# A change to a kernel

A Trainium2 kernel in Tile for eight cores. Each change is traced through the code before it is run; then its result is given, and at the end why.

## The inputs

From the reference program:

~~~python
kernel_name = 'mk_seq_preln_d1_jaxref_r2_0fa339'
~~~

The reference program's inputs, by name, type and shape, before any split over the cores:

~~~text
L0_attn_x: bfloat16 [2, 4096, 512]
L0_attn_ln_gamma: bfloat16 [512]
L0_attn_ln_beta: bfloat16 [512]
L0_attn_W_in: bfloat16 [2048, 512]
L0_attn_conv_w: bfloat16 [1024, 1, 4]
L0_attn_conv_b: bfloat16 [1024]
L0_attn_A_log: bfloat16 [1024, 16]
L0_attn_D_param: bfloat16 [1024]
L0_attn_W_xproj: bfloat16 [33, 1024]
L0_attn_W_dt: bfloat16 [1024, 33]
L0_attn_b_dt: bfloat16 [1024]
L0_attn_W_out: bfloat16 [512, 1024]
L0_ffn_cond: bfloat16 [4, 2048, 256]
L0_ffn_mask: bfloat16 [4, 2048]
L0_ffn_W_shared: bfloat16 [512, 512]
L0_ffn_W_expert: bfloat16 [512, 512]
L0_ffn_W_gate: bfloat16 [512, 7]
L0_ffn_bias: bfloat16 [512]
~~~

## The kernel

This version passes the check below. Parts that the changes do not touch are left out, as marked.

~~~python
from concourse import mybir
import concourse.bass as bass
DT = mybir.dt
ALU = mybir.AluOpType
ACTF = mybir.ActivationFunctionType
AX = mybir.AxisListType
BF = DT.bfloat16
FP = DT.float32
T = 512
NCH = 8
NS = 16
EPS = 1e-5
LIMIT = 9.9
def input_shard_spec():
    return {}
def clamped_layer(tc, ins, out):
    import contextlib
    nc = tc.nc
    V, S, G, PE = nc.vector, nc.scalar, nc.gpsimd, nc.tensor
    x_in = ins["L0_attn_x"]
    xpd = nc.dram_tensor("clamp_xp", [128, 33], FP)
    with contextlib.ExitStack() as es:
        cp = es.enter_context(tc.tile_pool(name="c_const", bufs=1))
        wk = es.enter_context(tc.tile_pool(name="c_wk", bufs=1))
        pm = es.enter_context(tc.psum_pool(name="c_ps", bufs=3))
        def load(shape, src, name):
            t = cp.tile(shape, BF, name=name)
            nc.sync.dma_start(out=t[:], in_=src)
            return t
        def f32(t, shape, name):
            r = cp.tile(shape, FP, name=name)
            V.tensor_copy(out=r[:], in_=t[:])
            return r
        idf = cp.tile([128, 128], FP, name="c_idf")
        G.memset(idf[:], 1.0)
        G.affine_select(out=idf[:], in_=idf[:], pattern=[[-1, 128]], compare_op=ALU.is_equal,
                        fill=0.0, base=0, channel_multiplier=1)
        ident = cp.tile([128, 128], BF, name="c_ident")
        V.tensor_copy(out=ident[:], in_=idf[:])
        mhalf = cp.tile([128, 1], FP, name="c_mhalf")
# ... lines 41 to 49 left out
        fb = load([128, 512], ins["L0_ffn_bias"][:].partition_broadcast(128), "c_fb")
        A = cp.tile([128, 8, NS], FP, name="c_A")
        S.activation(A[:], al[:], ACTF.Exp)
        V.tensor_scalar(out=A[:], in0=A[:], scalar1=-1.0, scalar2=None, op0=ALU.mult)
        iA = cp.tile([128, 8, NS], FP, name="c_iA")
        V.tensor_scalar(out=iA[:], in0=A[:], scalar1=1e-8, scalar2=None, op0=ALU.add)
        V.reciprocal(out=iA[:], in_=iA[:])
        def transposed(nm, src, rows, cols, name):
# ... lines 58 to 60 left out
            nat = wk.tile([p, nr, cols], BF, name=f"{name}_n", tag="c_nat")
            nc.sync.dma_start(out=nat[:], in_=src.rearrange("(j p) k -> p j k", p=p))
            t = cp.tile([pk, nk, rows], BF, name=name)
            for k in range(nk):
                for j in range(nr):
                    tp = pm.tile([pk, p], BF, name="c_tp", tag="c_tp")
# ... lines 67 to 70 left out
        woT = transposed("out", ins["L0_attn_W_out"][:], 512, 1024, "c_woT")
        wsT = transposed("sh", ins["L0_ffn_W_shared"][:], 512, 512, "c_wsT")
# ... lines 73 to 75 left out
        h = cp.tile([128, 8, NS], FP, name="c_h")
        xpre = cp.tile([128, 8, 131], FP, name="c_xpre")
        def rows_of(ps_shape, lhs, rhs, n, name):
            ps = pm.tile(ps_shape, FP, name=name, tag="c_mm")
            for k in range(n):
                PE.matmul(ps[:], lhsT=lhs(k), rhs=rhs(k), start=(k == 0), stop=(k == n - 1))
            return ps
        def norm(src, dst, sc, off):
            bst = wk.tile([128, 6], FP, name="c_bst")
            V.bn_stats(out=bst[:], in_=src[:])
            mv = wk.tile([128, 2], FP, name="c_mv")
            V.bn_aggr(out=mv[:], in_=bst[:])
            rs = wk.tile([128, 1], FP, name="c_rs")
            V.tensor_scalar(out=rs[:], in0=mv[:, 1:2], scalar1=sc, scalar2=off, op0=ALU.mult, op1=ALU.add)
            G.tensor_tensor(out=rs[:], in0=rs[:], in1=mhalf[:], op=ALU.pow)
            V.tensor_scalar(out=dst[:], in0=src[:], scalar1=mv[:, 0:1], scalar2=rs[:, 0:1], op0=ALU.subtract, op1=ALU.mult)
        def tile_of_tokens(bb, t0):
            xt = wk.tile([128, 512], BF, name="c_xt")
            nc.sync.dma_start(out=xt[:], in_=x_in[bb, bass.ds(t0, 128), :])
            xn = wk.tile([128, 512], BF, name="c_xn")
            norm(xt, xn, 1.0 + EPS, EPS * EPS)
            xnT = wk.tile([128, 4, 128], BF, name="c_xnT")
            for k in range(4):
                tp = pm.tile([128, 128], BF, name="c_tp", tag="c_tp")
# ... lines 100 to 102 left out
            zs = wk.tile([128, 8, 128], FP, name="c_zs")
# ... lines 104 to 109 left out
            acc = wk.tile([128, 8, 128], FP, name="c_acc")
# ... lines 111 to 116 left out
            xs = wk.tile([128, 8, 128], BF, name="c_xs")
            S.activation(xs[:], acc[:], ACTF.Silu)
            ps = rows_of([128, 33], lambda k: xs[:, k, :], lambda k: wxT[:, k, :], 8, "c_px")
            xp = wk.tile([128, 33], FP, name="c_xp")
            V.tensor_copy(out=xp[:], in_=ps[:])
            nc.sync.dma_start(out=xpd[:], in_=xp[:])
            bc = wk.tile([128, 128, 33], FP, name="c_bc")
# ... lines 124 to 126 left out
            xpb = wk.tile([33, 128], BF, name="c_xpb")
            V.tensor_copy(out=xpb[:], in_=ps[:])
            dtt = wk.tile([128, 8, 128], FP, name="c_dt")
# ... lines 130 to 133 left out
            y = wk.tile([128, 8, 128], FP, name="c_y")
            W = 16
            for t1 in range(0, 128, W):
                ts = slice(t1, t1 + W)
                a = wk.tile([128, W, 8, NS], FP, name="c_a", bufs=2)
                v = wk.tile([128, W, 8, NS], FP, name="c_v", bufs=2)
                def over(t):
                    return t.unsqueeze(2).to_broadcast([128, W, NS])
                def state(t):
                    return t.unsqueeze(1).to_broadcast([128, W, NS])
# ... lines 144 to 159 left out
            yz = wk.tile([128, 8, 128], BF, name="c_yz")
# ... lines 161 to 165 left out
            x2 = wk.tile([128, 512], FP, name="c_x2")
            V.tensor_tensor(out=x2[:], in0=ps[:], in1=xt[:], op=ALU.add)
            xf = wk.tile([128, 512], BF, name="c_xf")
            norm(x2, xf, 1.0, EPS)
            xfT = wk.tile([128, 4, 128], BF, name="c_xfT")
            for k in range(4):
                tp = pm.tile([128, 128], BF, name="c_tp", tag="c_tp")
# ... lines 173 to 175 left out
            lg = wk.tile([128, 8], FP, name="c_lg")
            V.memset(lg[:], -3.0e38)
            V.tensor_copy(out=lg[:, 0:7], in_=ps[:])
            m8 = wk.tile([128, 8], FP, name="c_m8")
            V.max(out=m8[:], in_=lg[:])
            nm = wk.tile([128, 1], FP, name="c_nm")
            V.tensor_scalar(out=nm[:], in0=m8[:, 0:1], scalar1=-1.0, scalar2=None, op0=ALU.mult)
            e2 = wk.tile([128, 2], FP, name="c_e2")
            S.activation(e2[:], m8[:, 0:2], ACTF.Exp, bias=nm[:])
            den = wk.tile([128, 1], FP, name="c_den")
# ... lines 186 to 188 left out
            ws = wk.tile([128, 1], FP, name="c_ws")
# ... lines 190 to 194 left out
            ot = wk.tile([128, 512], BF, name="c_ot")
# ... lines 196 to 202 left out
def kernel(tc, ins, outs):
    nc = tc.nc
    V, S, G, PE = nc.vector, nc.scalar, nc.gpsimd, nc.tensor
# ... lines 206 to 210 left out
    xgd = [nc.dram_tensor(f"xgd{c}", [8, 128, 512], BF) for c in range(NCH)]
    cd = [nc.dram_tensor(f"cd{c}", [NS, T], BF) for c in range(NCH)]
    og = [nc.dram_tensor(f"og{c}", [8, 128, 512], BF) for c in range(NCH)]
    import contextlib
    fp = tc.tile_pool(name="flag", bufs=1)
    es0 = contextlib.ExitStack()
    flag = es0.enter_context(fp).tile([1, 1], DT.int32, name="flag")
    with contextlib.ExitStack() as es:
        cp = es.enter_context(tc.tile_pool(name="const", bufs=1))
        pers = es.enter_context(tc.tile_pool(name="pers", bufs=1))
        wk = es.enter_context(tc.tile_pool(name="wk", bufs=2))
        sm = es.enter_context(tc.tile_pool(name="sm", bufs=4))
        ap_ = es.enter_context(tc.tile_pool(name="ap", bufs=10))
        gp = es.enter_context(tc.tile_pool(name="gp", bufs=3))
        psw = es.enter_context(tc.psum_pool(name="psw", bufs=3))
        psy = es.enter_context(tc.psum_pool(name="psy", bufs=2))
        psm = es.enter_context(tc.psum_pool(name="psm", bufs=3))
        rvd = [nc.dram_tensor(f"rvd{c}", [128, 8, 256], BF) for c in range(NCH - 1)]
        flags = pers.tile([1, 8, 1], FP, name="flags")
        rlast = pers.tile([128, 8, 256], BF, name="rlast")
        recv = rvd + [rlast]
        xpd = [nc.dram_tensor(f"xpd{c}", [8, 32, T], BF) for c in range(NCH)]
        xpe = [nc.dram_tensor(f"xpe{c}", [8, 1, T], BF) for c in range(NCH)]
        es.enter_context(tc.manual_schedule(engines={mybir.EngineType.PE, mybir.EngineType.Activation,
                                                     mybir.EngineType.DVE, mybir.EngineType.Pool}))
        x0 = [wk.tile([128, 512], BF, name="x0", tag="xt", bufs=4) for j in range(4)]
        win = wk.tile([128, 4, 512], BF, name="win", tag="wnat", bufs=1)
# ... lines 238 to 242 left out
        def load(shape, src, name, eng=None, dt=BF):
            t = cp.tile(shape, dt, name=name)
            (eng or nc.sync).dma_start(out=t[:], in_=src)
            return t
        def own(nm):
            return ins[nm][bass.ds(q * 256, 256)]
        al = load([128, 2, NS], own("L0_attn_A_log").rearrange("(m p) n -> p m n", p=128), "al", nc.scalar)
        xown = [None] * 3
        for c in (1, 2):
            xown[c] = cp.tile([128, 512], BF, name=f"xown{c}")
# ... lines 253 to 257 left out
        wxp = cp.tile([33, 256], BF, name="wxp")
# ... lines 259 to 264 left out
        wout = load([128, 4, 256], ins["L0_attn_W_out"][:, bass.ds(q * 256, 256)].rearrange("(j p) d -> p j d", p=128), "wout")
        wg = load([128, 4, 7], ins["L0_ffn_W_gate"][:].rearrange("(k p) e -> p k e", p=128), "wg")
        fb = load([1, 512], ins["L0_ffn_bias"][:].rearrange("(o f) -> o f", o=1), "fb")
        idf = cp.tile([128, 128], FP, name="idf")
        ident = cp.tile([128, 128], BF, name="ident")
        G.memset(idf[:], 1.0)
        G.affine_select(out=idf[:], in_=idf[:], pattern=[[-1, 128]], compare_op=ALU.is_equal,
                        fill=0.0, base=0, channel_multiplier=1)
        mhalf = cp.tile([128, 4], FP, name="mhalf")
        V.memset(mhalf[:], -0.5)
        lgs = cp.tile([128, 8], FP, name="lgs")
        V.memset(lgs[:], -3.0e38)
        mone = cp.tile([128, 1], FP, name="mone")
        V.memset(mone[:], -1.0)
        ones1 = cp.tile([1, 128], BF, name="ones1")
        V.memset(ones1[:], 1.0)
        dmat = cp.tile([128, 65], BF, name="dmat")
        V.memset(dmat[:], 0.0)
        V.tensor_copy(out=ident[:], in_=idf[:])
# ... lines 284 to 287 left out
        hm = cp.tile([128, 2], FP, name="hm")
        V.tensor_reduce(out=hm[:], in_=idf[:].rearrange("p (h r) -> p h r", h=2), axis=AX.X, op=ALU.add)
        drep = cp.tile([128, 65, NS], BF, name="drep")
        def ln_tiles(xts, res):
            n = len(xts)
            mv = sm.tile([128, 4, 2], FP, name="mv")
            for i, xt in enumerate(xts):
                bst = sm.tile([128, 6], FP, name="bst")
                V.bn_stats(out=bst[:], in_=xt[:])
                V.bn_aggr(out=mv[:, i, :], in_=bst[:])
            vv = sm.tile([128, 4], FP, name="vv")
            V.tensor_scalar(out=vv[:, 0:n], in0=mv[:, 0:n, 1], scalar1=1.0 + EPS, scalar2=EPS * EPS,
                            op0=ALU.mult, op1=ALU.add)
            rs = sm.tile([128, 4], FP, name="rs")
            G.tensor_tensor(out=rs[:, 0:n], in0=vv[:, 0:n], in1=mhalf[:, 0:n], op=ALU.pow)
            yield
            for i, xt in enumerate(xts):
                xn = wk.tile([128, 512], BF, name="xn")
                V.tensor_scalar(out=xn[:], in0=xt[:], scalar1=mv[:, i, 0:1], scalar2=rs[:, i:i + 1],
                                op0=ALU.subtract, op1=ALU.mult)
                tp = psm.tile([128, 4, 128], BF, name="tp", tag="mm")
# ... lines 309 to 312 left out
        def f32(src, shape, name):
            t = cp.tile(shape, FP, name=name)
            V.tensor_copy(out=t[:], in_=src)
            return t
        A = cp.tile([128, 2, NS], FP, name="A")
        iA = cp.tile([128, 2, NS], FP, name="iA")
        Am = cp.tile([128, 2, NS], FP, name="Am")
        xm = pers.tile([128, NCH, 4], FP, name="xm")
        bTs = [pers.tile([128, 4, NS], BF, name=f"bT{c}") for c in range(NCH)]
        iAb = cp.tile([128, 2, NS], BF, name="iAb")
        iAr = cp.tile([128, 2, NS], FP, name="iAr")
        wt = cp.tile([128, 4, 4, 128], BF, name="wt")
        biasx = cp.tile([128, 4], FP, name="biasx")
        cdg = cp.tile([128, 2, 4, 128], BF, name="cdg")
        idg = cp.tile([128, 2, NS, 128], BF, name="idg")
        wxT = cp.tile([128, 2, 33], BF, name="wxT")
        sel = cp.tile([128, 32], BF, name="sel")
        selF = cp.tile([128, 32], FP, name="selF")
        wdBC = cp.tile([128, 2, 128], BF, name="wdBC")
        wd0 = cp.tile([4, 2, 128], BF, name="wd0")
        iAT = cp.tile([NS, 2, 128], BF, name="iAT")
        def prep_in():
            bps = psy.tile([128, 4], FP, name="bps", tag="yp0", bufs=1)
            for k in range(4):
                tp = psm.tile([128, 4, 128], BF, name="tp", tag="mm")
                for m in range(4):
                    PE.transpose(out=tp[:, m, :], in_=win[:, m, k * 128:(k + 1) * 128], identity=ident[:])
                wraw = wk.tile([128, 4, 128], BF, name="wraw", tag="ot", bufs=2)
# ... lines 341 to 347 left out
        def prep_conv():
            for m in range(2):
                for k in range(4):
                    V.tensor_scalar(out=cdg[:, m, k, :], in0=ident[:], scalar1=cwf[:, m, k:k + 1], scalar2=None, op0=ALU.mult)
            tp = psm.tile([128, 2, 34], BF, name="tpx", tag="mm")
            for m in range(2):
                PE.transpose(out=tp[:, m, 0:33], in_=wxp[:, m * 128:(m + 1) * 128], identity=ident[0:33, 0:33])
            V.tensor_copy(out=wxT[:], in_=tp[:, :, 0:33])
        def prep_A():
            S.activation(A[:], al[:], ACTF.Exp)
            V.tensor_scalar(out=A[:], in0=A[:], scalar1=-1.0, scalar2=None, op0=ALU.mult)
            V.tensor_scalar(out=iA[:], in0=A[:], scalar1=1e-8, scalar2=None, op0=ALU.add)
            V.reciprocal(out=iA[:], in_=iA[:])
            V.tensor_scalar(out=Am[:], in0=A[:], scalar1=0.001, scalar2=None, op0=ALU.mult)
            V.tensor_copy(out=iAb[:], in_=iA[:])
            V.tensor_copy(out=iAr[:], in_=iAb[:])
        def prep_x():
            V.tensor_reduce(out=selF[:], in_=idf[:].rearrange("p (r n) -> p n r", n=32), axis=AX.X, op=ALU.add)
            V.tensor_copy(out=sel[:], in_=selF[:])
            rp = wk.tile([128, 2, 132], BF, name="rep", bufs=1)
# ... lines 368 to 371 left out
            for wid, src, dst in ((128, lambda m: rp[:, m, 0:128], wdBC), (4, lambda m: rp[:, m, 128:132], wd0),
                                  (NS, lambda m: iAb[:, m, :], iAT)):
                tp = psm.tile([wid, 2, 128], BF, name="tpw", tag="mm")
# ... lines 375 to 377 left out
        woT = cp.tile([128, 2, 512], BF, name="woT")
        wsT = cp.tile([128, 4, 512], BF, name="wsT")
        weT = cp.tile([128, 4, 512], BF, name="weT")
        carry = [cp.tile([128, NS], BF, name=f"carry{m}") for m in range(2)]
        def late_weights():
            for m in range(2):
                for n in range(NS):
                    G.tensor_scalar(out=idg[:, m, n, :], in0=ident[:], scalar1=iAr[:, m, n:n + 1], scalar2=None, op0=ALU.mult)
        def ffn_weights():
            yield 0
            for i, (nm, dst) in enumerate((("L0_ffn_W_shared", wsT), ("L0_ffn_W_expert", weT))):
                src = wk.tile([128, 4, 512], BF, name="wffn", tag="wnat", bufs=1)
                nc.sync.dma_start(out=src[:], in_=ins[nm][:].rearrange("(j p) k -> p j k", p=128))
                yield 32 + i * 9
                for k in range(4):
                    tp = psm.tile([128, 4, 128], BF, name="tp", tag="mm")
                    for j in range(4):
                        PE.transpose(out=tp[:, j, :], in_=src[:, j, k * 128:(k + 1) * 128], identity=ident[:])
                    yield 33 + i * 9 + k
                    S.copy(dst[:, k, :], tp[:].rearrange("p a b -> p (a b)"))
            for m in range(2):
                tp = psm.tile([128, 4, 128], BF, name="tp", tag="mm")
                for j in range(4):
                    PE.transpose(out=tp[:, j, :], in_=wout[:, j, m * 128:(m + 1) * 128], identity=ident[:])
                yield 45 + m
                S.copy(woT[:, m, :], tp[:].rearrange("p a b -> p (a b)"))
        cc = es.enter_context(tc.collective(
            replica_groups=[list(range(8))],
            shared_outs=[t[:] for t in recv + xgd[1:] + xpd + xpe + og + [flags]], sems=4 * NCH + 1))
        sems = cc.sems
        st = [dict() for _ in range(NCH)]
        hold = [False]
        def fe0(c):
# ... lines 411 to 413 left out
            else:
                xt = wk.tile([128, 512], BF, name="xt", tag="xt", bufs=4)
                nc.sync.dma_start(out=xt[:], in_=x_in[bass.ds(b, 1), bass.ds(q * 128 + c * T, 128), :].rearrange("o p f -> (o p) f"))
            yield 4
            mv = sm.tile([128, 2], FP, name="mv1")
            bst = sm.tile([128, 6], FP, name="bst")
# ... lines 420 to 423 left out
            vv = sm.tile([128, 1], FP, name="vv1")
            V.tensor_scalar(out=vv[:], in0=mv[:, 1:2], scalar1=1.0 + EPS, scalar2=EPS * EPS, op0=ALU.mult, op1=ALU.add)
            rs = sm.tile([128, 1], FP, name="rs1")
            G.tensor_tensor(out=rs[:], in0=vv[:], in1=mhalf[:, 0:1], op=ALU.pow)
            yield 12
            xn = wk.tile([128, 512], BF, name="xn")
            V.tensor_scalar(out=xn[:], in0=xt[:], scalar1=mv[:, 0:1], scalar2=rs[:, 0:1], op0=ALU.subtract, op1=ALU.mult)
            yield 13
            tp = psm.tile([128, 4, 128], BF, name="tp", tag="mm")
# ... lines 433 to 435 left out
            snd = wk.tile([128, 512], BF, name="xsnd", bufs=1)
# ... lines 437 to 440 left out
            xnT = wk.tile([128, 4, 4, 128], BF, name="xnT", bufs=2)
# ... lines 442 to 444 left out
        def in_proj_x(c, f=None):
# ... lines 446 to 448 left out
            xpre = wk.tile([128, 2, T + 3], BF, name="xpre", bufs=2)
# ... lines 450 to 454 left out
            for m in range(2):
                ps = psm.tile([128, T], FP, name="ps_in", tag="mm")
# ... lines 457 to 464 left out
        def pre_x(c, fn=ACTF.Identity):
            d = st[c]
            yield 6
            xs = wk.tile([128, 2, T], BF, name="xs", bufs=3)
            d["xs"] = xs
            for m in range(2):
                ps = psm.tile([128, T], FP, name="ps_cv", tag="mm")
                for k in range(4):
                    PE.matmul(ps[:], lhsT=cdg[:, m, k, :], rhs=d["xpre"][:, m, k:k + T], start=(k == 0), stop=(k == 3))
                    if k == 1:
                        yield 2 * m + 7
                yield 2 * m + 8
                S.activation(xs[:, m, :], ps[:], fn, bias=cbf[:, m:m + 1])
        def pre_z(c, fn=ACTF.Identity):
            d = st[c]
            yield 10
            zs = wk.tile([128, 2, T], BF, name="zs", bufs=4)
            d["zs"] = zs
            for m in range(2):
                ps = psm.tile([128, T], FP, name="ps_z", tag="mm")
                for k in range(4):
                    PE.matmul(ps[:], lhsT=wt[:, k, 2 + m, :], rhs=d["xnT"][:, :, k, :], start=(k == 0), stop=(k == 3))
                    if k == 1:
                        yield 2 * m + 11
                yield 2 * m + 12
                S.activation(zs[:, m, :], ps[:], fn, bias=biasx[:, 2 + m:3 + m])
        def pre_dt(c, fn=ACTF.Identity):
            d = st[c]
            yield 14
            dtt = wk.tile([128, 2, T], FP, name="dtt")
            d["dt"] = dtt
            g, gD = d["g"]
            for m in range(2):
                ps = psm.tile([128, T], FP, name="ps_dt", tag="mm")
                PE.matmul(ps[:], lhsT=wdBC[:, m, :], rhs=g[:], start=True, stop=False)
                PE.matmul(ps[:], lhsT=wd0[:, m, :], rhs=gD[:], start=False, stop=True)
                yield 15 + m
                S.activation(dtt[:, m, :], ps[:], fn, bias=bdtf[:, m:m + 1])
        def act_group(cx, cz, cd_):
            yield 19
            if cx is not None:
                xs = st[cx]["xs"]
                S.activation(xs[:], xs[:], ACTF.Silu)
            for z in cz:
                zs = st[z]["zs"]
                S.activation(zs[:], zs[:], ACTF.Silu)
            hold[0] = True
            yield 21
            xp = xproj(cx) if cx is not None else None
            if xp is not None:
                next(xp)
                next(xp)
                next(xp)
            if cd_ is not None:
                dtt = st[cd_]["dt"]
                S.activation(dtt[:], dtt[:], ACTF.Softplus)
                st[cd_]["dtok"] = True
            hold[0] = False
            yield 25
            if xp is not None:
                run(xp)
        def silu_x(c):
            yield 5
            xs = st[c]["xs"]
            S.activation(xs[:], xs[:], ACTF.Silu)
        def xproj(c):
            d = st[c]
            yield 23
            xs = d["xs"]
            ps = psm.tile([33, T], FP, name="ps_xp", tag="mm")
            for m in range(2):
                PE.matmul(ps[:], lhsT=wxT[:, m, :], rhs=xs[:, m, :], start=(m == 0), stop=(m == 1))
            yield 24
            xpb = wk.tile([33, T], BF, name="xpb", bufs=1)
            S.copy(xpb[:], ps[:])
            sem = sems[4 * c + 1]
            n = cc.remote_dma_broadcast_einops(xpd[c][:], xpb[0:32, :], remote_sem=sem, repeat="R p f -> S R p f")
            n += cc.remote_dma_broadcast_einops(xpe[c][:], xpb[32:33, :], remote_sem=sem, repeat="R p f -> S R p f")
            yield 28
            cc.wait_inc(sem, n, acquire=[xpd[c][:], xpe[c][:]])
            g = wk.tile([128, T], BF, name="g")
            gd = wk.tile([4, T], BF, name="gd")
            d["g"] = [g, gd]
            nc.sync.dma_start(out=g[:], in_=xpd[c][bass.ds(b * 4, 4)].rearrange("r n t -> (r n) t"))
            nc.sync.dma_start(out=gd[:], in_=xpe[c][bass.ds(b * 4, 4)].rearrange("r n t -> (r n) t"))
        def x_tr(c):
            d = st[c]
            yield 1
            xs = d["xs"]
            tp = psm.tile([128, 4, 2, 128], BF, name="tp_xT", tag="mm")
            for i in range(4):
                for m in range(2):
                    PE.transpose(out=tp[:, i, m, :], in_=xs[:, m, i * 128:(i + 1) * 128], identity=ident[:])
            yield 2
            xT = wk.tile([128, 2, 4, 2, 128], BF, name="xT", bufs=3)
            S.activation(xT[:, 0], tp[:], ACTF.Copy, scale=hm[:, 0:1])
            if c == 0:
                V.tensor_scalar(out=xT[:, 1], in0=tp[:], scalar1=hm[:, 1:2], scalar2=None, op0=ALU.mult)
            else:
                S.activation(xT[:, 1], tp[:], ACTF.Copy, scale=hm[:, 1:2])
            d["xT"] = xT
            for i in range(4):
                yield 10 + i
                mj = wk.tile([128, 2, 2, 128], BF, name="mj", tag="jk", bufs=1)
                V.tensor_scalar(out=mj[:], in0=xT[:, :, i], scalar1=0.2785, scalar2=None, op0=ALU.max, op1=ALU.max,
                                accum_out=xm[:, c, i:i + 1])
        def fe2(c):
            d = st[c]
            yield 0
            g, gD = d["g"]
            psc = psm.tile([NS, T], FP, name="ps_c", tag="mm")
            PE.matmul(psc[:], lhsT=sel[:, 16:32], rhs=g[:], start=True, stop=True)
            psb = psm.tile([128, 4, NS], FP, name="ps_bt", tag="mm")
            for i in range(4):
                PE.matmul(psb[:, i, :], lhsT=g[:, i * 128:(i + 1) * 128], rhs=sel[:, 0:16], start=True, stop=True,
                          skip_group_check=True)
            yield 1
            crow = wk.tile([NS, T], BF, name="crow", bufs=1)
            S.copy(crow[:], psc[:])
            nc.sync.dma_start(out=cd[c][:], in_=crow[:])
            d["crow"] = crow
            bT = bTs[c]
            S.copy(bT[:], psb[:])
            yield 3
            bl = wk.tile([128, NS], BF, name="bl", bufs=3)
            V.tensor_tensor(out=bl[:], in0=drep[:, 64, :], in1=bT[:, 3, :], op=ALU.mult)
            d["bl"] = bl
            bd = wk.tile([128, 4, 65, NS], BF, name="bd")
            d["bd"] = bd
            for i in range(4):
                V.tensor_tensor(out=bd[:, i], in0=drep[:], in1=bT[:, i, :].unsqueeze(1).to_broadcast([128, 65, NS]), op=ALU.mult)
                yield 4 + i
        def fe3(c):
            d = st[c]
            yield 19
            g = d["g"][0]
            psb2 = psm.tile([NS, T], FP, name="ps_b", tag="mm")
            PE.matmul(psb2[:], lhsT=sel[:, 0:16], rhs=g[:], start=True, stop=True)
            yield 22
            crow = d["crow"]
            cbp = wk.tile([NS, T], BF, name="cbp", bufs=1)
            V.tensor_tensor(out=cbp[:], in0=psb2[:], in1=crow[:], op=ALU.mult)
            xg = wk.tile([128, 2, T], BF, name="xg", bufs=3)
            d["xg"] = xg
            yield 23
            for m in range(2):
                ps = psm.tile([128, T], FP, name="ps_g", tag="mm")
                PE.matmul(ps[:], lhsT=iAT[:, m, :], rhs=cbp[:], start=True, stop=True)
                yield 25 + 2 * m
                V.scalar_tensor_tensor(out=xg[:, m, :], in0=ps[:], scalar=dpf[:, m:m + 1], in1=d["xs"][:, m, :],
                                       op0=ALU.add, op1=ALU.mult)
        def load_cbc(c, ng):
            t = wk.tile([128, 4, T], BF, name="cbc", bufs=3)
            nc.sync.dma_start(out=t[:].rearrange("p n t -> p (n t)"),
                              in_=cd[c][ng * 4:ng * 4 + 4, :].rearrange("n t -> (n t)").partition_broadcast(128))
            st[c].setdefault("cbc", {})[ng] = t
        SL = [(c, ng, m, k) for c in range(NCH) for ng in range(4) for m in range(2) for k in range(4)]
        NSL = len(SL)
        LA, LW, LAG = 9, 2, 9
        at, wps, gts, cgs = {}, {}, {}, {}
        def emit_a(s):
            c, ng, m, k = SL[s]
            n = ng * 4 + k
            a = ap_.tile([128, T], FP, name="a")
            S.activation(a[:], st[c]["dt"][:, m, :], ACTF.Exp, scale=A[:, m, n:n + 1], bias=Am[:, m, n:n + 1])
            at[s] = a
        def emit_w(s):
# ... lines 632 to 634 left out
            wp = psw.tile([128, T], FP, name="wp")
# ... lines 636 to 645 left out
        def emit_scan(s):
# ... lines 647 to 649 left out
            if k == 0:
                gts[g] = gp.tile([128, 4, T], BF, name="gt")
# ... lines 652 to 654 left out
            if k % 2:
                if k == 1:
                    cgs[g] = gp.tile([128, 4, T], BF, name="cg", bufs=3)
# ... lines 658 to 660 left out
                E = V if c == NCH - 1 and ng == 3 and m == 1 else G
                E.tensor_tensor(out=cgs[g][:, ks, :], in0=gt[:, ks, :], in1=st[c]["cbc"][ng][:, ks, :], op=ALU.mult)
        def emit_y(s):
# ... lines 664 to 666 left out
            if n == 0:
                d[("yp", m)] = psy.tile([128, T], FP, name=f"yp{m}", bufs=1)
                if m == 0:
                    d["yz"] = wk.tile([128, 2, T], BF, name="yz")
# ... lines 671 to 674 left out
                def fin():
                    V.tensor_tensor(out=d["yz"][:, m, :], in0=yp[:], in1=d["zs"][:, m, :], op=ALU.mult)
                later.append([2, fin])
        later = []
        def run_later(all_=False):
            for e in list(later):
                e[0] -= 1
                if e[0] < 0 or all_:
                    later.remove(e)
                    e[1]()
        def be(c):
# ... lines 686 to 688 left out
            xr = wk.tile([128, 512], BF, name="xr", bufs=2)
            for h in range(2):
                nc.sync.dma_start(out=xr[h * 64:(h + 1) * 64, :], in_=x_in[h, bass.ds(pid * 64 + c * T, 64), :])
            yield 15
            snd = wk.tile([128, 8, 4, 64], BF, name="snd", tag="wnat", bufs=1)
            for j in range(4):
                ps = psm.tile([128, T], FP, name="ps_o", tag="mm")
                for m in range(2):
                    PE.matmul(ps[:], lhsT=woT[:, m, j * 128:(j + 1) * 128], rhs=d["yz"][:, m, :], start=(m == 0), stop=(m == 1))
                (V.tensor_copy if last and j % 2 else S.copy)(snd[:, :, j, :], ps[:].rearrange("p (s t) -> p s t", s=8))
                yield 16 + j
            n = cc.remote_dma_broadcast_einops(recv[c][:], snd[:].rearrange("p s j t -> p s (j t)"), remote_sem=sems[4 * c + 2],
                                               rearrange="R p S f -> S p R f")
            yield 27
# ... lines 703 to 705 left out
            else:
                rt = wk.tile([128, 8, 256], BF, name="rt", bufs=1)
                nc.sync.dma_start(out=rt[:], in_=recv[c][:])
            yield 30
            rv = rt[:].rearrange("p r (j t) -> p r j t", j=4)
            ps = psm.tile([128, 512], FP, name="ps_x2", tag="mm")
            PE.matmul(ps[:], lhsT=ident[:], rhs=xr[:], start=True, stop=False, skip_group_check=True)
            for h in range(2):
                for r in range(4):
                    for j in range(4):
                        PE.matmul(ps[h * 64:(h + 1) * 64, j * 128:(j + 1) * 128], lhsT=rv[:, h * 4 + r, j, :], rhs=ident[:],
                                  start=False, stop=(h == 1 and r == 3 and j == 3), skip_group_check=True)
                    if r % 2:
                        yield 30 + 2 * h + (r + 1) // 2
            x2 = wk.tile([128, 512], FP, name="x2", bufs=1)
            SE = V if fast else G
            nmu = sm.tile([128, 1], FP, name="nmu")
            rs = sm.tile([128, 1], FP, name="rs2")
            vv = sm.tile([128, 1], FP, name="vv2")
            xf = wk.tile([128, 512], BF, name="xf", bufs=1)
            if fast:
                bst = sm.tile([128, 6], FP, name="bst")
                mv = sm.tile([128, 2], FP, name="mv1")
# ... lines 729 to 734 left out
            else:
                s1 = sm.tile([128, 1], FP, name="s1")
                S.activation(x2[:], ps[:], ACTF.Identity, accum_out=s1[:])
                yield 36 if fast else 36
                G.tensor_scalar(out=nmu[:], in0=s1[:], scalar1=-1.0 / 512, scalar2=None, op0=ALU.mult)
                yield 36 if fast else 38
                jk = wk.tile([128, 512], BF, name="jk", bufs=1)
                s2 = sm.tile([128, 1], FP, name="s2")
                S.activation(jk[:], x2[:], ACTF.Square, bias=nmu[:], accum_out=s2[:])
                yield 36 if fast else 40
                G.tensor_scalar(out=vv[:], in0=s2[:], scalar1=1.0 / 512, scalar2=EPS, op0=ALU.mult, op1=ALU.add)
                G.tensor_tensor(out=rs[:], in0=vv[:], in1=mhalf[:, 0:1], op=ALU.pow)
                G.tensor_scalar(out=xf[:], in0=x2[:], scalar1=nmu[:, 0:1], scalar2=rs[:, 0:1], op0=ALU.add, op1=ALU.mult)
            yield 36 if fast else 43
            tp = psm.tile([128, 4, 128], BF, name="tp", tag="mm")
            for k in range(4):
                PE.transpose(out=tp[:, k, :], in_=xf[:, k * 128:(k + 1) * 128], identity=ident[:])
            yield 37 if fast else 44
            xfT = wk.tile([128, 4, 128], BF, name="xfT", bufs=1)
            S.copy(xfT[:], tp[:])
            yield 38 if fast else 45
            pg = psm.tile([128, 7], FP, name="ps_gate", tag="mm")
            for k in range(4):
                PE.matmul(pg[:], lhsT=xfT[:, k, :], rhs=wg[:, k, :], start=(k == 0), stop=(k == 3))
            yield 39 if fast else 46
            lg = lgs
            S.copy(lg[:, 0:7], pg[:])
            p1 = psm.tile([128, 512], FP, name="ps_sh", tag="mm")
            for k in range(4):
                PE.matmul(p1[:], lhsT=xfT[:, k, :], rhs=wsT[:, k, :], start=(k == 0), stop=False)
                if k == 1:
                    yield 40 if fast else 47
            PE.matmul(p1[:], lhsT=ones1[:], rhs=fb[:], start=False, stop=True)
            if not fast:
                yield 48
            m8 = sm.tile([128, 8], FP, name="m8")
            V.max(out=m8[:], in_=lg[:])
            nm = sm.tile([128, 1], FP, name="nm")
            SE.tensor_scalar(out=nm[:], in0=m8[:, 0:1], scalar1=-1.0, scalar2=None, op0=ALU.mult)
            yield 41 if fast else 50
            e2 = sm.tile([128, 2], FP, name="e2")
            S.activation(e2[:], m8[:, 0:2], ACTF.Exp, bias=nm[:])
            sh = wk.tile([128, 512], FP, name="sh", bufs=1)
            S.copy(sh[:], p1[:])
            p2 = psm.tile([128, 512], FP, name="ps_ex", tag="mm")
            for k in range(4):
                PE.matmul(p2[:], lhsT=xfT[:, k, :], rhs=weT[:, k, :], start=(k == 0), stop=(k == 3))
                if k == 1:
                    yield 42 if fast else 51
            yield 43 if fast else 53
            den = sm.tile([128, 1], FP, name="den")
# ... lines 786 to 790 left out
            ew = sm.tile([128, 2], FP, name="ew")
            SE.tensor_scalar(out=ew[:], in0=e2[:], scalar1=den[:, 0:1], scalar2=None, op0=ALU.mult)
            wsum = sm.tile([128, 1], FP, name="wsum")
            SE.tensor_tensor(out=wsum[:], in0=ew[:, 0:1], in1=ew[:, 1:2], op=ALU.add)
            SE.tensor_tensor(out=sh[:], in0=sh[:], in1=x2[:], op=ALU.add)
            yield 44 if fast else 57
            ot = wk.tile([128, 512], BF, name="ot")
            V.scalar_tensor_tensor(out=ot[:], in0=p2[:], scalar=wsum[:, 0:1], in1=sh[:], op0=ALU.mult, op1=ALU.add)
            n = cc.remote_dma_broadcast_einops(og[c][:], ot[:], remote_sem=sems[4 * c + 3], repeat="R p f -> S R p f")
            yield 48 if fast else 62
# ... lines 801 to 804 left out
        def run(g):
            for _ in g:
                pass
        xnT0 = wk.tile([128, 4, 4, 128], BF, name="xnT", bufs=2)
# ... lines 809 to 835 left out
        V.tensor_copy(out=drep[:], in_=dmat[:].unsqueeze(2).to_broadcast([128, 65, NS]))
# ... lines 837 to 864 left out
        def step(s):
            for e in list(streams):
                while e[0] <= s:
                    try:
                        e[0] = e[2] + next(e[1])
                    except StopIteration:
                        streams.remove(e)
                        break
        def start(g, base):
            streams.append([base + next(g), g, base])
        def bound():
            yield 2
            tp = psm.tile([NS, 2, 128], FP, name="ps_ia", tag="mm")
# ... lines 878 to 880 left out
            im = sm.tile([NS, 1], FP, name="im")
            V.tensor_reduce(out=im[:], in_=tp[:].rearrange("p a b -> p (a b)"), axis=AX.X, op=ALU.min)
            dg = sm.tile([NS, NS], FP, name="dg")
            V.tensor_scalar(out=dg[:], in0=idf[0:NS, 0:NS], scalar1=im[:, 0:1], scalar2=-1.0, op0=ALU.mult, op1=ALU.mult)
            o16 = sm.tile([NS, 128], FP, name="o16", bufs=1)
            V.memset(o16[:], 1.0)
            yield 4
            pr = psm.tile([128, NS], FP, name="ps_ir", tag="mm")
            PE.matmul(pr[:], lhsT=o16[:], rhs=dg[:], start=True, stop=True)
            yield 5
            ir = sm.tile([128, NS], FP, name="ir", bufs=1)
            V.tensor_copy(out=ir[:], in_=pr[:])
            bm = sm.tile([128, NCH, 4], FP, name="bm", bufs=1)
            ba = sm.tile([128, 4, NS], FP, name="ba", bufs=2)
            for c in range(NCH):
                G.tensor_tensor(out=ba[:], in0=bTs[c][:], in1=ir[:].unsqueeze(1).to_broadcast([128, 4, NS]), op=ALU.mult)
                V.tensor_reduce(out=bm[:, c, :], in_=ba[:], axis=AX.X, op=ALU.max, apply_absolute_value=True)
                yield 6 + c
            V.tensor_tensor(out=bm[:], in0=bm[:], in1=xm[:], op=ALU.mult)
            mx = sm.tile([128, 1], FP, name="mx")
            V.tensor_reduce(out=mx[:], in_=bm[:].rearrange("p a b -> p (a b)"), axis=AX.X, op=ALU.max)
            yield 15
            tq = psm.tile([1, 128], FP, name="ps_mx", tag="mm")
            PE.transpose(out=tq[:], in_=mx[:], identity=idf[:])
            yield 16
            m1 = sm.tile([1, 1], FP, name="m1")
            V.tensor_reduce(out=m1[:], in_=tq[:], axis=AX.X, op=ALU.max)
            n = cc.remote_dma_broadcast_einops(flags[:], m1[:], remote_sem=sems[4 * NCH], repeat="R p f -> S p R f")
            yield 22
            cc.wait_inc(sems[4 * NCH], n, acquire=[flags[:]])
            V.tensor_reduce(out=m1[:], in_=flags[:].rearrange("p r f -> p (r f)"), axis=AX.X, op=ALU.max)
            V.tensor_scalar(out=flag[:], in0=m1[:], scalar1=LIMIT, scalar2=None, op0=ALU.is_gt)
        next_a = next_w = 0
        for c in range(NCH):
            B = c * 32
            o = [0] * 10
            if c == 0:
                streams.append([0, ip1, 0])
                start(fe3(0), -18)
                start(pre_x(1), -6)
                start(silu_x(1), 0)
                start(xproj(1), -14)
                start(pre_z(1), 2)
                o = [16, 9, 2, 2, 6, 4, 2, 3, 2, 6]
            if c + 1 < NCH:
                start(fe2(c + 1), B + o[0])
                start(x_tr(c + 1), B + o[1])
# ... lines 928 to 973 left out
~~~

## The check

Each version is built for the chip and then run in the instruction-level simulator with its race detector on. The run must end, and the outputs must be finite and agree with the reference within bounds. A version can fail by a data race, a semaphore race, a deadlock, NaN or inf, wrong values, a read of memory that it has not written, or a refusal by the build. The simulator fills memory that was never written with NaN and refuses most reads of bytes that still belong to an earlier tile. Tile gives a tile its slot at its first write; tiles of one tag take their slots in the order in which the code first writes them, while other ready work may be reordered; a deadlock over slots is found when the kernel is built.

## Change 1, to the kernel above

~~~diff
--- before.py
+++ after.py
@@ -318,7 +318,7 @@
         iA = cp.tile([128, 2, NS], FP, name="iA")
         Am = cp.tile([128, 2, NS], FP, name="Am")
         xm = pers.tile([128, NCH, 4], FP, name="xm")
-        bTs = [pers.tile([128, 4, NS], BF, name=f"bT{c}") for c in range(NCH)]
+        bTs = pers.tile([128, 4 * NCH, NS], BF, name="bTs")
         iAb = cp.tile([128, 2, NS], BF, name="iAb")
         iAr = cp.tile([128, 2, NS], FP, name="iAr")
         wt = cp.tile([128, 4, 4, 128], BF, name="wt")
@@ -464,7 +464,7 @@
                 S.activation(xpre[:, m, 3:T + 3], ps[:], ACTF.Identity, bias=biasx[:, m:m + 1])
         def pre_x(c, fn=ACTF.Identity):
             d = st[c]
-            yield 6
+            yield 7
             xs = wk.tile([128, 2, T], BF, name="xs", bufs=3)
             d["xs"] = xs
             for m in range(2):
@@ -472,12 +472,12 @@
                 for k in range(4):
                     PE.matmul(ps[:], lhsT=cdg[:, m, k, :], rhs=d["xpre"][:, m, k:k + T], start=(k == 0), stop=(k == 3))
                     if k == 1:
-                        yield 2 * m + 7
-                yield 2 * m + 8
+                        yield 2 * m + 8
+                yield 2 * m + 9
                 S.activation(xs[:, m, :], ps[:], fn, bias=cbf[:, m:m + 1])
         def pre_z(c, fn=ACTF.Identity):
             d = st[c]
-            yield 10
+            yield 15
             zs = wk.tile([128, 2, T], BF, name="zs", bufs=4)
             d["zs"] = zs
             for m in range(2):
@@ -485,12 +485,12 @@
                 for k in range(4):
                     PE.matmul(ps[:], lhsT=wt[:, k, 2 + m, :], rhs=d["xnT"][:, :, k, :], start=(k == 0), stop=(k == 3))
                     if k == 1:
-                        yield 2 * m + 11
-                yield 2 * m + 12
+                        yield 2 * m + 16
+                yield 2 * m + 17
                 S.activation(zs[:, m, :], ps[:], fn, bias=biasx[:, 2 + m:3 + m])
         def pre_dt(c, fn=ACTF.Identity):
             d = st[c]
-            yield 14
+            yield 19
             dtt = wk.tile([128, 2, T], FP, name="dtt")
             d["dt"] = dtt
             g, gD = d["g"]
@@ -498,7 +498,7 @@
                 ps = psm.tile([128, T], FP, name="ps_dt", tag="mm")
                 PE.matmul(ps[:], lhsT=wdBC[:, m, :], rhs=g[:], start=True, stop=False)
                 PE.matmul(ps[:], lhsT=wd0[:, m, :], rhs=gD[:], start=False, stop=True)
-                yield 15 + m
+                yield 20 + m
                 S.activation(dtt[:, m, :], ps[:], fn, bias=bdtf[:, m:m + 1])
         def act_group(cx, cz, cd_):
             yield 19
@@ -564,7 +564,7 @@
                 S.activation(xT[:, 1], tp[:], ACTF.Copy, scale=hm[:, 1:2])
             d["xT"] = xT
             for i in range(4):
-                yield 10 + i
+                yield 4 + i
                 mj = wk.tile([128, 2, 2, 128], BF, name="mj", tag="jk", bufs=1)
                 V.tensor_scalar(out=mj[:], in0=xT[:, :, i], scalar1=0.2785, scalar2=None, op0=ALU.max, op1=ALU.max,
                                 accum_out=xm[:, c, i:i + 1])
@@ -583,8 +583,8 @@
             S.copy(crow[:], psc[:])
             nc.sync.dma_start(out=cd[c][:], in_=crow[:])
             d["crow"] = crow
-            bT = bTs[c]
-            S.copy(bT[:], psb[:])
+            bT = bTs[:, 4 * c:4 * c + 4, :]
+            S.copy(bT, psb[:])
             yield 3
             bl = wk.tile([128, NS], BF, name="bl", bufs=3)
             V.tensor_tensor(out=bl[:], in0=drep[:, 64, :], in1=bT[:, 3, :], op=ALU.mult)
@@ -689,24 +689,24 @@
             xr = wk.tile([128, 512], BF, name="xr", bufs=2)
             for h in range(2):
                 nc.sync.dma_start(out=xr[h * 64:(h + 1) * 64, :], in_=x_in[h, bass.ds(pid * 64 + c * T, 64), :])
-            yield 15
+            yield 12
             snd = wk.tile([128, 8, 4, 64], BF, name="snd", tag="wnat", bufs=1)
             for j in range(4):
                 ps = psm.tile([128, T], FP, name="ps_o", tag="mm")
                 for m in range(2):
                     PE.matmul(ps[:], lhsT=woT[:, m, j * 128:(j + 1) * 128], rhs=d["yz"][:, m, :], start=(m == 0), stop=(m == 1))
+                yield 13 + j
                 (V.tensor_copy if last and j % 2 else S.copy)(snd[:, :, j, :], ps[:].rearrange("p (s t) -> p s t", s=8))
-                yield 16 + j
             n = cc.remote_dma_broadcast_einops(recv[c][:], snd[:].rearrange("p s j t -> p s (j t)"), remote_sem=sems[4 * c + 2],
                                                rearrange="R p S f -> S p R f")
-            yield 27
+            yield 25
             cc.wait_inc(sems[4 * c + 2], n, acquire=[recv[c][:]])
             if last:
                 rt = rlast
             else:
                 rt = wk.tile([128, 8, 256], BF, name="rt", bufs=1)
                 nc.sync.dma_start(out=rt[:], in_=recv[c][:])
-            yield 30
+            yield 28
             rv = rt[:].rearrange("p r (j t) -> p r j t", j=4)
             ps = psm.tile([128, 512], FP, name="ps_x2", tag="mm")
             PE.matmul(ps[:], lhsT=ident[:], rhs=xr[:], start=True, stop=False, skip_group_check=True)
@@ -716,13 +716,14 @@
                         PE.matmul(ps[h * 64:(h + 1) * 64, j * 128:(j + 1) * 128], lhsT=rv[:, h * 4 + r, j, :], rhs=ident[:],
                                   start=False, stop=(h == 1 and r == 3 and j == 3), skip_group_check=True)
                     if r % 2:
-                        yield 30 + 2 * h + (r + 1) // 2
+                        yield 28 + 2 * h + (r + 1) // 2
             x2 = wk.tile([128, 512], FP, name="x2", bufs=1)
             SE = V if fast else G
             nmu = sm.tile([128, 1], FP, name="nmu")
             rs = sm.tile([128, 1], FP, name="rs2")
             vv = sm.tile([128, 1], FP, name="vv2")
             xf = wk.tile([128, 512], BF, name="xf", bufs=1)
+            yield 33
             if fast:
                 bst = sm.tile([128, 6], FP, name="bst")
                 mv = sm.tile([128, 2], FP, name="mv1")
@@ -735,53 +736,62 @@
             else:
                 s1 = sm.tile([128, 1], FP, name="s1")
                 S.activation(x2[:], ps[:], ACTF.Identity, accum_out=s1[:])
-                yield 36 if fast else 36
+                yield 35
                 G.tensor_scalar(out=nmu[:], in0=s1[:], scalar1=-1.0 / 512, scalar2=None, op0=ALU.mult)
-                yield 36 if fast else 38
+                yield 37
                 jk = wk.tile([128, 512], BF, name="jk", bufs=1)
                 s2 = sm.tile([128, 1], FP, name="s2")
                 S.activation(jk[:], x2[:], ACTF.Square, bias=nmu[:], accum_out=s2[:])
-                yield 36 if fast else 40
+                yield 39
                 G.tensor_scalar(out=vv[:], in0=s2[:], scalar1=1.0 / 512, scalar2=EPS, op0=ALU.mult, op1=ALU.add)
                 G.tensor_tensor(out=rs[:], in0=vv[:], in1=mhalf[:, 0:1], op=ALU.pow)
                 G.tensor_scalar(out=xf[:], in0=x2[:], scalar1=nmu[:, 0:1], scalar2=rs[:, 0:1], op0=ALU.add, op1=ALU.mult)
-            yield 36 if fast else 43
+            yield 33 if fast else 42
             tp = psm.tile([128, 4, 128], BF, name="tp", tag="mm")
             for k in range(4):
                 PE.transpose(out=tp[:, k, :], in_=xf[:, k * 128:(k + 1) * 128], identity=ident[:])
-            yield 37 if fast else 44
+            yield 34 if fast else 44
             xfT = wk.tile([128, 4, 128], BF, name="xfT", bufs=1)
             S.copy(xfT[:], tp[:])
-            yield 38 if fast else 45
+            yield 35 if fast else 45
             pg = psm.tile([128, 7], FP, name="ps_gate", tag="mm")
             for k in range(4):
                 PE.matmul(pg[:], lhsT=xfT[:, k, :], rhs=wg[:, k, :], start=(k == 0), stop=(k == 3))
-            yield 39 if fast else 46
+            yield 36 if fast else 46
             lg = lgs
             S.copy(lg[:, 0:7], pg[:])
-            p1 = psm.tile([128, 512], FP, name="ps_sh", tag="mm")
-            for k in range(4):
-                PE.matmul(p1[:], lhsT=xfT[:, k, :], rhs=wsT[:, k, :], start=(k == 0), stop=False)
-                if k == 1:
-                    yield 40 if fast else 47
-            PE.matmul(p1[:], lhsT=ones1[:], rhs=fb[:], start=False, stop=True)
-            if not fast:
+            def shared():
+                p1 = psm.tile([128, 512], FP, name="ps_sh", tag="mm")
+                for k in range(4):
+                    PE.matmul(p1[:], lhsT=xfT[:, k, :], rhs=wsT[:, k, :], start=(k == 0), stop=False)
+                    if k == 1:
+                        yield 37 if fast else 55
+                PE.matmul(p1[:], lhsT=ones1[:], rhs=fb[:], start=False, stop=True)
+                d["p1"] = p1
+            if fast:
+                yield from shared()
+            else:
                 yield 48
             m8 = sm.tile([128, 8], FP, name="m8")
             V.max(out=m8[:], in_=lg[:])
             nm = sm.tile([128, 1], FP, name="nm")
             SE.tensor_scalar(out=nm[:], in0=m8[:, 0:1], scalar1=-1.0, scalar2=None, op0=ALU.mult)
-            yield 41 if fast else 50
+            yield 38 if fast else 50
             e2 = sm.tile([128, 2], FP, name="e2")
             S.activation(e2[:], m8[:, 0:2], ACTF.Exp, bias=nm[:])
+            if not fast:
+                yield 54
+                yield from shared()
+                yield 56
             sh = wk.tile([128, 512], FP, name="sh", bufs=1)
-            S.copy(sh[:], p1[:])
+            S.copy(sh[:], d["p1"][:])
+            yield 38 if fast else 57
             p2 = psm.tile([128, 512], FP, name="ps_ex", tag="mm")
             for k in range(4):
                 PE.matmul(p2[:], lhsT=xfT[:, k, :], rhs=weT[:, k, :], start=(k == 0), stop=(k == 3))
                 if k == 1:
-                    yield 42 if fast else 51
-            yield 43 if fast else 53
+                    yield 39 if fast else 58
+            yield 40 if fast else 59
             den = sm.tile([128, 1], FP, name="den")
             SE.tensor_tensor(out=den[:], in0=e2[:, 0:1], in1=e2[:, 1:2], op=ALU.add)
             if fast:
@@ -793,11 +803,11 @@
             wsum = sm.tile([128, 1], FP, name="wsum")
             SE.tensor_tensor(out=wsum[:], in0=ew[:, 0:1], in1=ew[:, 1:2], op=ALU.add)
             SE.tensor_tensor(out=sh[:], in0=sh[:], in1=x2[:], op=ALU.add)
-            yield 44 if fast else 57
+            yield 41 if fast else 62
             ot = wk.tile([128, 512], BF, name="ot")
             V.scalar_tensor_tensor(out=ot[:], in0=p2[:], scalar=wsum[:, 0:1], in1=sh[:], op0=ALU.mult, op1=ALU.add)
             n = cc.remote_dma_broadcast_einops(og[c][:], ot[:], remote_sem=sems[4 * c + 3], repeat="R p f -> S R p f")
-            yield 48 if fast else 62
+            yield 47 if fast else 69
             cc.wait_inc(sems[4 * c + 3], n, acquire=[og[c][:]])
             for h in range(2):
                 nc.sync.dma_start(out=out[h, c * T:(c + 1) * T, :].rearrange("(r p) f -> r p f", r=8),
@@ -891,11 +901,10 @@
             ir = sm.tile([128, NS], FP, name="ir", bufs=1)
             V.tensor_copy(out=ir[:], in_=pr[:])
             bm = sm.tile([128, NCH, 4], FP, name="bm", bufs=1)
-            ba = sm.tile([128, 4, NS], FP, name="ba", bufs=2)
-            for c in range(NCH):
-                G.tensor_tensor(out=ba[:], in0=bTs[c][:], in1=ir[:].unsqueeze(1).to_broadcast([128, 4, NS]), op=ALU.mult)
-                V.tensor_reduce(out=bm[:, c, :], in_=ba[:], axis=AX.X, op=ALU.max, apply_absolute_value=True)
-                yield 6 + c
+            ba = wk.tile([128, NCH * 4, NS], BF, name="ba", tag="jk", bufs=1)
+            G.tensor_tensor(out=ba[:], in0=bTs[:], in1=ir[:].unsqueeze(1).to_broadcast([128, NCH * 4, NS]), op=ALU.mult)
+            yield 10
+            V.tensor_reduce(out=bm[:].rearrange("p a b -> p (a b)"), in_=ba[:], axis=AX.X, op=ALU.max, apply_absolute_value=True)
             V.tensor_tensor(out=bm[:], in0=bm[:], in1=xm[:], op=ALU.mult)
             mx = sm.tile([128, 1], FP, name="mx")
             V.tensor_reduce(out=mx[:], in_=bm[:].rearrange("p a b -> p (a b)"), axis=AX.X, op=ALU.max)
@@ -913,15 +922,15 @@
         next_a = next_w = 0
         for c in range(NCH):
             B = c * 32
-            o = [0] * 10
+            o = [6] + [0] * 9
             if c == 0:
                 streams.append([0, ip1, 0])
                 start(fe3(0), -18)
-                start(pre_x(1), -6)
+                start(pre_x(1), -7)
                 start(silu_x(1), 0)
                 start(xproj(1), -14)
-                start(pre_z(1), 2)
-                o = [16, 9, 2, 2, 6, 4, 2, 3, 2, 6]
+                start(pre_z(1), -3)
+                o = [16, 9, 2, 1, 1, -1, 2, 3, 2, 6]
             if c + 1 < NCH:
                 start(fe2(c + 1), B + o[0])
                 start(x_tr(c + 1), B + o[1])
~~~

### Trace

1. Hunks in order.
 - `bTs`: eight `pers` tiles [128,4,16] become one [128,32,16] bf16 tile.
 - `pre_x`, `pre_z`, `pre_dt`: step offsets +1, +5, +5.
 - `x_tr`: the `mj` writes (tag `jk`, bufs=1) move from 10..13 to 4..7.
 - `fe2`: `bT` is now a slice of `bTs`.
 - `be`: offsets move, `yield 13 + j` now sits before the copy, a `yield 33` is added, and the shared-expert matmuls move into `shared()`, placed at 54..56 on the slow path; `ps_ex` at 57..62.
 - `bound`: `ba` becomes one bf16 tile in tag `jk`, with one multiply and one reduce.
 - Chunk loop: `o[0]` is 6 for c>=1; `o[3..5]` and two direct starts change for c=0.

2. `bTs` indices. c=0 writes rows 0..3, c=3 writes 12..15, c=7 writes 28..31, through `bTs[:, 4 * c:4 * c + 4, :]`. That covers all 32 rows without overlap. `S.copy(bT, psb[:])` is [128,4,16] to [128,4,16], ScalarE from PSUM to SBUF, legal. `bT[:, 3, :]` and `bT[:, i, :].unsqueeze(1)` index an access pattern of the same rank as before. Bytes: 32*16*2 = 1024 against 8*128 = 1024, though 8 smaller tiles may have been padded; no growth.

3. Does the wide read in `bound` meet rows not yet written? Formerly row group 7 was multiplied after seven yields, at bound-step 12; now everything is read at bound-step 5. Row group 7 is written by `fe2(7)`, started at c=6 with base 192+6=198, so its copy is emitted at 199. The start of `bound` stands in the left-out lines 928 to 973. `xm` was formerly last written by `x_tr(7)` at 192+13=205 and read at bound-step 13, so a correct earlier base was at least about 192. A base of 195 or more puts the read at 200, after 199. A base in the last chunk (224 or later) closes it with wide room. The printed lines do not fix which; a narrow band of bases would fail, and none is shown.

4. `xm` itself: `mj` for c+1=7 is now at 196..199, and `bound` reads `xm` after bound-step 10 instead of 13. The writer moved six steps earlier and the reader three, so the margin grew. `x_tr` writes `xT` at its step 2, before step 4, so the read of `xT[:, :, i]` follows its producer. For c=0 the base 9 gives 13..16, also after 11.

5. `ba` in tag `jk`: sizes are 32*16*2=1024, `mj` 2*2*128*2=1024, be's `jk` 512*2=1024 bytes; the slot does not grow. It has one slot, held from Pool's multiply at bound-step 5 to VectorE's reduce at step 10. Could another `jk` writer come between and wait for a reduce that stands behind it? `mj` is a VectorE write. Were it issued between, VectorE would wait for its own later reduce and hang. The last `mj` is at 199, so a `bound` reading complete `bTs` (after 199) multiplies after it.

6. The other writer is `S.activation(jk[:], x2[:], ACTF.Square...)` at be-step 37. If it falls within the window, ScalarE stalls until the reduce. VectorE before the reduce runs scans, which need `a` tiles from ScalarE; `LA = 9` suggests those were issued up to nine slices ahead, and the window is five steps. So even this overlap need not cycle through scans. `emit_scan` and the start lines are partly left out, so no overlap is established.

7. `ba` operands: Pool multiplies two SBUF operands into bf16 SBUF with no PSUM. The reduce is a max, [128,32,16] to `bm` viewed [128,32], fp32 output, along the free axis, legal for VectorE; a max does not accumulate. Does bf16 rounding alter `flag`? At most about 0.4 percent of a bound compared with `LIMIT = 9.9`. Only a bound sitting beside the limit would flip, and a flip on either side selects a path; nothing shows the value there.

8. Activation order, c>=1. `pre_z` emits its second `zs` activation at step 19, and `act_group` emits Silu over `zs` after its own `yield 19`. Likewise `pre_dt` writes half 1 of `dtt` at 21 and Softplus follows `yield 21`. Is there an inversion? `step` walks `streams` in start order, so at equal steps the earlier-started stream emits first. The start calls are left out. The order of `o`, with `o[3..5]` tracking the three pre generators exactly, suggests they start before the group. With equal bases this is legal but has no slack, one of the tightest places.

9. c=0 compensation: `pre_x` 7+1 = old 6+2; `pre_z` 15+1 = old 10+6; `pre_dt` 19-1 = old 14+4. The direct starts do the same: 7-7 = 6-6, and 15-3 = 10+2. In the c=0 chunk these generators are unchanged in time, which also identifies those `o` entries.

10. `be` head: matmuls over `d["yz"]` move from 15 to 12. `yz` half 1 is finished by `fin`, appended with count 2. With `LAG = 9`, slice 31 gives about step 40, and fin about 42 or 43, that is 10 or 11 past the next chunk's start. A be base at that start leaves 12 just behind; the base is unseen. The copy now follows its yield; `ps` is still the same tile on resume, and the broadcast follows the fourth copy at 16, so all four `snd[:, :, j, :]` are written.

11. Single-buffer tiles in slow `be`: `x2` is used from 33 to 57..62 (`sh` plus `x2` at 59), and the next chunk's write is at 65 if bases are 32 apart. `sh` 56..62 against 88. `xfT` 44..58 against 76. None overlap. In the fast `be`, `x2` also comes at 33+32=65.

12. PSUM tag `mm`, three slots. In slow `be`, `ps_x2` is live 28..33, `tp` 42..44, `ps_gate` 45..46, `ps_sh` 54..56, `ps_ex` 57..62. The next chunk's `ps_x2` at 60 overlaps `ps_ex` until 62, leaving one slot for others. `fe2` takes two at once (`ps_c`, `ps_bt`), at relative 6..7 after the `o[0]` change. `pre_*` tiles go one at a time at 7..21. With be bases on chunk starts, 60..62 is relative 28..30, where `fe3` ends its `ps_g` at 27. A fourth tile need not hang either, as long as the holder's matmuls stand ahead of it and its release precedes in ScalarE or VectorE order.

13. `shared()` stores `d["p1"]` before `S.copy(sh[:], d["p1"][:])` on both paths: fast runs it before `m8`, slow before 56. `d` is the per-chunk dictionary already used as `d["yz"]`. `start=(k == 0)` begins the group and the `ones1` matmul stops it. The tile's own PSUM slot has no other group in it, so, as the Trainium skill's PSUM page describes first_mm clearing a whole bank, nothing else is cleared.

14. Waits: both `cc.wait_inc` calls keep their `n` and semaphores; only their steps move (25, 69 or 47). Increments and targets are unchanged.

15. Weighing. No printed line gives a certain fault. The remaining risks are the one-slot `jk` sharing and the equal-step Silu/Softplus order, both hanging on unseen start lines. The riskiest new access is `in0=bTs[:]` and its `ba` slot. The forecast is that the version passes, with deadlock over slots as the main alternative.

Verdict before the run: it passes the check (chance of passing: 72 in 100).

### Result

The version read memory that it had not written, or went out of bounds.

~~~text
concourse.bass_interp.WorkerFailure: Worker process crashed during simulation: 1 (exit code 1), 3 (exit code 1), 4 (exit code 1), 5 (exit code 1), 6 (exit code 1), 7 (exit code 1), 8 (exit code 1)
Worker 1 raised RuntimeError: Attempt to read data for sbuf tensor woT_215 (id: 54) accessed memory that's uninitialized
(The other workers' errors are in this exception's `raised`, and on stderr.)
~~~

## Trying a fix

Worker 1 reports a read of the SBUF tensor `woT_215` (id 54) while uninitialized. Only `ffn_weights` writes `woT`: its copies follow `yield 45 + m`, steps 45 and 46 of that stream. Its reader is the `ps_o` matmul in `be`, which the change moved from `yield 15` to `yield 12`. The start calls are left out; likely bases are 0 and 32, so the first read moved from 47 to 44, ahead of both copies. A read emitted before the write gets no dependency on it. The repair must put both copies before the reader again. Advancing the producer by the same three steps keeps the earlier `be`; the second FFN weight precedes it in the generator, so it must advance too. `wsT` and `weT` are read much later in `be`.

~~~diff
--- before.py
+++ after.py
@@ -389,10 +389,10 @@
                 src = wk.tile([128, 4, 512], BF, name="wffn", tag="wnat", bufs=1)
                 nc.sync.dma_start(out=src[:], in_=ins[nm][:].rearrange("(j p) k -> p j k", p=128))
-                yield 32 + i * 9
+                yield 32 + i * 6
                 for k in range(4):
                     tp = psm.tile([128, 4, 128], BF, name="tp", tag="mm")
                     for j in range(4):
                         PE.transpose(out=tp[:, j, :], in_=src[:, j, k * 128:(k + 1) * 128], identity=ident[:])
-                    yield 33 + i * 9 + k
+                    yield 33 + i * 6 + k
                     S.copy(dst[:, k, :], tp[:].rearrange("p a b -> p (a b)"))
             for m in range(2):
@@ -400,5 +400,5 @@
                 for j in range(4):
                     PE.transpose(out=tp[:, j, :], in_=wout[:, j, m * 128:(m + 1) * 128], identity=ident[:])
-                yield 45 + m
+                yield 42 + m
                 S.copy(woT[:, m, :], tp[:].rearrange("p a b -> p (a b)"))
         cc = es.enter_context(tc.collective(
~~~

The `woT` copies come at 42 and 43, three steps earlier like the reader, so the old order returns whatever the two bases are. The second `wffn` is also last read three steps earlier, ahead of `snd` in tag `wnat`. The new risk is PSUM tag `mm`: near step 38 a `tp` likely meets `ps_c` and `ps_bt`, filling three slots, each freed by an early ScalarE copy. A second hidden fault in the moved `be` or `bound` remains possible. Chance of passing: 77 in 100.

The patched version passed the check.

The run confirms that the patched version passes, though not on a chip. The patch cures the fault: both copies precede the reader again. It gives up no part of the change, only three steps of spacing in the second weight's preparation. The try says the second FFN weight "must advance too", which holds only while the generator keeps its order; the `woT` loop reads only `wout` and `ident` and could instead stand before the weights loop. The bases 0 and 32 were guesses at left-out lines; the three changed `yield` lines were not tested apart.

## Why change 1 failed

Tile tracks dependencies in the order in which code is emitted, so a matmul waits only for writers emitted ahead of it. Before the change, the order of the step offsets alone protected these lines: `be` read at its step 15, one step after the second copy with the likely bases. On a chip, by the code, at least the first `ps_o` matmuls of chunk 0's output projection would multiply by whatever SBUF held.

The trace in hindsight. Step 10 took up the move of `yield 15` to `yield 12` and asked only about `d["yz"]`, the `rhs` of the matmul; its `lhsT` was never asked for its writer. No step visits `ffn_weights`, which the diff leaves alone.

The printed clue was `yield 45 + m` against a reader moved three steps earlier, where the old margin was a single step if the bases are 0 and 32. Neither start line is printed, so this was a strong suspicion rather than a proof.

Step 15 named the `jk` slot and the Silu order as the remaining risks and forecast a pass, with a deadlock over slots as the main alternative. That forecast was wrong, and so was its list of risks, which left out the order of the `woT` copies and their reader. The failing run reported neither of the two, and the patched version passes with both as change 1 left them.

To carry over. When a step offset moves a consumer earlier in a hand-ordered schedule, check the writer of every operand, weights prepared once by another stream included, and compare the step at which that write is emitted with the step of the earliest moved read.
